# A change to a kernel

A Trainium2 kernel in raw Bass. Each change is traced through the code before it is run; then its result is given, and at the end why.

## The inputs

The reference program's inputs, by name, type and shape:

~~~text
x: float32 [12500, 256]
src: int32 [200000]
dst: int32 [200000]
edge_weight: float32 [200000]
L0_gnn_W: float32 [256, 256]
L0_gnn_b: float32 [256]
L0_gnn_W1: float32 [256, 256]
L0_gnn_b1: float32 [256]
L0_gnn_W2: float32 [256, 256]
L0_gnn_b2: float32 [256]
L0_mix_w_qkv: float32 [256, 768]
L0_mix_b_qkv: float32 [768]
L0_mix_kln_g: float32 [32]
L0_mix_kln_b: float32 [32]
L0_mix_vln_g: float32 [32]
L0_mix_vln_b: float32 [32]
L0_mix_w1: float32 [256, 256]
L0_mix_b1: float32 [256]
L0_mix_w2: float32 [256, 256]
L0_mix_b2: float32 [256]
L0_ffn_gamma: float32 [256]
L0_ffn_beta: float32 [256]
L0_ffn_Wr: float32 [256, 8]
L0_ffn_br: float32 [8]
L0_ffn_W1: float32 [8, 256, 512]
L0_ffn_b1: float32 [8, 512]
L0_ffn_W2: float32 [8, 512, 256]
L0_ffn_b2: float32 [8, 256]
~~~

## The kernel

This version passes the check below. Parts that the changes do not touch are left out, as marked.

~~~python
from contextlib import ExitStack
import concourse.bass as bass
from concourse import mybir
P = 128
N_NODES, D, N_EDGES = 12500, 256, 200000
HEADS, HEADC = 8, 32
N_EXPERTS, HIDDEN = 8, 512
EPS = 1e-5
DC = D // P
HC = HIDDEN // P
BLOCKS = -(-N_NODES // P)
assert BLOCKS % 2 == 0
NODES = BLOCKS * P
# ... lines 14 to 16 left out
STEP_TILES = 16
STEPS = 104
TILES = STEPS * STEP_TILES
# ... lines 20 to 23 left out
DST_BITS = 14
SPARE = 6
assert ((1 << DST_BITS) - NODES) % (SPARE * P) == 0 and NODES < 1 << DST_BITS and SPARE * D <= TILES
GRANULE_BITS = 3
GRANULE = 1 << GRANULE_BITS
LOT = 28
# ... lines 30 to 46 left out
SIDE = LOT // SIDES
# ... lines 48 to 53 left out
TOP = 2
X_UNROLL = 4
PARTS = (70, 28)
assert sum(PARTS) == BLOCKS
PART_FROM = (0, PARTS[0])
LOGIT_BLOCKS = -(-BLOCKS * N_EXPERTS // D)
assert PARTS[0] >= 2 * LOGIT_BLOCKS and LOGIT_BLOCKS % 2 == 0
GROUPS = len(PARTS) * N_EXPERTS
# ... lines 62 to 68 stand in the diff
DOWN = HC * D + D
PLACE_CHUNK = 14
assert all(n % PLACE_CHUNK == 0 for n in PARTS)
BACK = 7
TAIL = 4
BACK_CHUNKS, TAIL_CHUNKS = PARTS[0] // BACK, PARTS[1] // TAIL
assert BACK_CHUNKS * BACK == PARTS[0] and TAIL_CHUNKS * TAIL == PARTS[1] and BACK_CHUNKS % 2 == 0
F32, I32, BF16 = mybir.dt.float32, mybir.dt.int32, mybir.dt.bfloat16
# ... lines 77 to 79 left out
def start_after(eng, sem, count):
    if not isinstance(count, int) or count > 0:
        eng.wait_ge(sem, count)
class Shared:
    pass
def gps_layer(nc, A, out):
    with ExitStack() as whole:
# ... lines 87 to 97 left out
        k.sb = lambda name, shape, dt=F32, ctx=whole: ctx.enter_context(nc.sbuf_tensor(name, shape, dt))
        k.ps = lambda name, shape, ctx: ctx.enter_context(nc.psum_tensor(name, shape, F32))
        k.records, k.granules = [], []
        for r in range(2):
            records = nc.dram_tensor(f"records{r}", [P * TILES // GRANULE, 2 * GRANULE], F32).ap()
            k.granules.append(records)
            k.records.append(records.rearrange("g (r w) -> (g r) w", w=2))
        k.place_dram = nc.dram_tensor("place_dram", [2, LOTS, BLOCKS], BF16).ap()
        k.places_dram = nc.dram_tensor("places_dram", [STEPS, STEP_TILES], I32).ap()
        k.xn_dram = nc.dram_tensor("xn_dram", [NODES + AHEAD * P, D], F32).ap()
# ... lines 108 to 114 stand in the diff
        k.ident = k.sb("ident", [P, P])
        k.ones = k.sb("ones", [P, P])
        k.eps = k.sb("eps", [P, 1])
        k.arena = k.sb("arena", [P, 7 * DC * D])
        parts = iter(range(0, 7 * DC * D, DC * D))
        wide = lambda: k.arena[:, bass.ds(next(parts), DC * D)].rearrange("p (c n) -> p c n", c=DC)
        k.gcn_w = wide()
# ... lines 122 to 137 left out
        with ExitStack() as sums:
# ... lines 139 to 146 left out
            def naturals(eng, n, count):
                _, values = nc.values_load_multi_w_load_instructions(
# ... lines 149 to 170 left out
def sort_phases(k, ctx):
# ... lines 172 to 174 left out
    def lent(columns, dt=F32):
        s.taken += columns
        assert s.taken <= BLOCKS * D
        return room[:, s.taken - columns:s.taken].bitcast(dt)
    s.lent = lent
# ... lines 180 to 182 left out
    s.before = lent(LOT * P // 2, BF16).rearrange("p (c e) -> p c e", e=P)
# ... lines 184 to 200 left out
def setup(k, s):
    nc, A = k.nc, k.A
    with ExitStack() as ctx:
        sb = lambda name, shape, dt=F32: k.sb(name, shape, dt, ctx)
        lent = s.lent
# ... lines 206 to 208 left out
        zero = lent(TILES)
# ... lines 210 to 225 left out
        row_i = sb("row_i", [P, 1], I32)
        row = sb("row", [P, 1])
# ... lines 228 to 277 left out
        zero_made, zeroed = k.sem("zero_made"), k.sem("zeroed")
# ... lines 279 to 291 left out
        with nc.Block() as block:
            @block.sync
            def _(sp):
# ... lines 295 to 300 left out
                sp.wait_ge(zero_made, 1)
                for r in range(2):
                    for half in range(2):
# ... lines 304 to 309 stand in the diff
                sp.dma_start(k.xn_dram[NODES:, :].rearrange("(t p) d -> p t d", p=P), pad).then_inc(zeroed, 16)
                sp.wait_ge(rows_cast, 1)
                with nc.allow_non_contiguous_dma(reason="rows of 98 words, two for each lot"):
# ... lines 313 to 316 left out
                sp.wait_ge(places_ready, 1)
                sp.dma_start(k.places_dram, places_i[0:STEPS, :]).then_inc(places_out, 16)
                sp.wait_ge(places_out, 16)
# ... lines 320 to 326 stand in the diff
                    for to, b in ((gcn_b, A["gnn_b"]), (gcn_b1, A["gnn_b1"]), (k.mix_b1, A["mix_b1"])):
                        act.dma_start(to[:, :], col(b)).then_inc(small_in, 16)
                    act.dma_start(bqkv[:, :], A["b_qkv"].rearrange("(a n) -> a n", a=1)).then_inc(small_in, 16)
# ... lines 330 to 343 left out
                with act.Fori(0, LOTS // 4) as i:
                    for r in range(4):
                        act.wait_ge(hist_done, 4 * i + r + 1 + HIST_CREDIT)
                        act.activation(s.counts[0:CNT_ROWS, bass.ds(4 * i + r, 1), :],
                                       ps_cnt[r][0:CNT_ROWS, 0:BLOCKS].unsqueeze(1), ACT.Copy).then_inc(cnt_copied, 1)
                for w, to in enumerate((gcn_WT, k.wqT)):
                    act.wait_ge(wT_ready, w + 1)
                    act.activation(to[:, :, :], psW[:, :, 0:D], ACT.Copy).then_inc(wT_copied, 1)
                act.wait_ge(folded, 1)
                act.activation(k.gcn_w[:, :, :], psO[:, :].rearrange("p (c n) -> p c n", c=DC),
                               ACT.Copy).then_inc(fold_copied, 1)
                act.wait_ge(turned_done, 1)
                act.activation(place_rows[:, :, :],
                               ps_cnt[3][0:LOTS, 0:2 * P].rearrange("p (j b) -> p j b", j=2)[:, :, 0:BLOCKS],
                               ACT.Copy).then_inc(rows_cast, 1)
            @block.gpsimd
            def _(pool):
                pool.iota(iota_i[:, :], pattern=[[1, P]], base=0, channel_multiplier=0).then_inc(iota_made, 1)
                pool.iota(step_tile_i[:, :], pattern=[[1, STEP_TILES]], base=0,
                          channel_multiplier=STEP_TILES).then_inc(iota_made, 1)
                pool.iota(row_i[:, :], pattern=[[0, 1]], base=-2, channel_multiplier=1).then_inc(iota_made, 1)
                pool.iota(granule_i[:, :], pattern=[[1, GROUPS_OUT * P]], base=0, channel_multiplier=0).then_inc(iota_made, 1)
                pool.iota(granule_col_i[:, :], pattern=[[P, GROUPS_OUT]], base=NOWHERE // 2,
                          channel_multiplier=1).then_inc(iota_made, 1)
                pool.memset(zero, 0.0).then_inc(zero_made, 1)
# ... lines 369 to 375 left out
                pool.affine_select(out=k.ident[:, :], in_=k.ident[:, :], compare_op=ALU.not_equal, fill=1.0,
                                   base=0, pattern=[[-1, P]], channel_multiplier=1).then_inc(diag_made, 1)
                pool.affine_select(out=tri[:, :], in_=tri[:, :], compare_op=ALU.is_gt, fill=0.0,
                                   base=0, pattern=[[1, P]], channel_multiplier=-1).then_inc(diag_made, 1)
                pool.affine_select(out=k.valid[:, :], in_=k.valid[:, :], compare_op=ALU.is_ge, fill=0.0,
                                   base=N_NODES - 1, pattern=[[-P, BLOCKS]],
                                   channel_multiplier=-1).then_inc(diag_made, 1)
                pool.affine_select(out=differ[:, :], in_=differ[:, :], compare_op=ALU.not_equal, fill=1.0,
                                   base=0, pattern=[[-1, P]], channel_multiplier=1).then_inc(diag_made, 1)
                pool.wait_ge(diag_made, 4)
                pool.affine_select(out=differ[:, :], in_=differ[:, :], compare_op=ALU.not_equal, fill=-1.0,
                                   base=1, pattern=[[-1, P]], channel_multiplier=1).then_inc(diag_made, 1)
            @block.vector
            def _(dve):
# ... lines 390 to 410 left out
                dve.tensor_copy(row[:, :], row_i[:, :]).then_inc(const_cast, 1)
# ... lines 412 to 415 left out
                dve.tensor_scalar(is_block[:, :], row[:, :], float(BLOCKS - 2), None, ALU.is_lt).then_inc(const_cast, 1)
                dve.tensor_scalar(s.before[0:CNT_ROWS, :, :],
                                  k.iota_row[0:CNT_ROWS, 0:LOT].unsqueeze(2).to_broadcast([CNT_ROWS, LOT, P]),
                                  row[0:CNT_ROWS, :], None, ALU.is_gt).then_inc(const_cast, 1)
# ... lines 420 to 424 left out
                dve.tensor_scalar(tmp_i, src, P - 1, 14, ALU.bitwise_and, ALU.logical_shift_left).then_inc(piece_done, 1)
                dve.wait_ge(piece_done, 1)
                dve.tensor_copy(s.pieces[:, 0, :], tmp_i).then_inc(piece_done, 1)
                dve.tensor_scalar(block_i, dst, (P - 1) << 7, None, ALU.bitwise_and).then_inc(piece_done, 1)
                dve.wait_ge(piece_done, 3)
                dve.tensor_copy(s.pieces[:, 1, :], block_i).then_inc(piece_done, 1)
                dve.tensor_scalar(tmp_i, dst, P - 1, None, ALU.bitwise_and).then_inc(piece_done, 1)
# ... lines 432 to 442 left out
                dve.tensor_scalar(edges_i[:, :], upto[:, LOTS - 1:LOTS], float(P - 1), None, ALU.add).then_inc(offs, 1)
# ... lines 444 to 447 left out
                dve.tensor_scalar(odd_i[:, :], ahead_i[:, :], GRANULE - 1, None, ALU.bitwise_and).then_inc(offs, 1)
# ... lines 449 to 461 left out
                dve.tensor_scalar(run3_i[:, :], run_i[:, :], float(GRANULE - 1), None, ALU.add).then_inc(offs, 1)
# ... lines 463 to 610 left out
    ctx = ExitStack()
    with ctx:
        sb = lambda name, shape, dt=F32: k.sb(name, shape, dt, ctx)
# ... lines 614 to 627 left out
        lane2 = sb("sort_lane2", [P, LOT, 2], BF16)
# ... lines 629 to 821 left out
def degrees_rows_table(k):
    nc, A = k.nc, k.A
    TRIPS = TILES // P
    GROUP = P // 2
# ... lines 826 to 836 left out
    HIGH, LOW = P // 32, 32
    EW_PIECES = 3
    WIDE = EW_PIECES * HIGH
    HALF_BANK = GROUP // 2
    READY = [BLOCKS * P * j // TILES_USED for j in range(TRIPS)] + [BLOCKS]
    assert TRIPS * P == TILES and HALF_BANK * WIDE <= 512 and HEAD + 1 == LEAD and LEAD + 3 < NORMS <= GROUPS_T + LEAD
    assert all(READY[j + 1] <= NORM * (2 * j + 2 + LEAD) for j in range(TRIPS))
    with ExitStack() as ctx:
        sb = lambda name, shape, dt=F32: k.sb(name, shape, dt, ctx)
        lent = k.acc[:, BLOCKS - 2 * TRIPS:, :].rearrange("p (r g) w -> p r g w", r=2)
# ... lines 847 to 867 left out
        of_block = sb("rows_of_block", [P, 2, BLOCKS])
        at_high = sb("rows_at_high", [P, GROUP, HIGH], BF16)
        at_low = sb("rows_at_low", [P, 2, GROUP, LOW], BF16)
        weighted = sb("rows_weighted", [P, 2, GROUP, EW_PIECES, HIGH], BF16)
# ... lines 872 to 910 left out
        ready = lambda j: range(READY[j], READY[j + 1])
# ... lines 912 to 920 left out
        with nc.Block() as block:
# ... lines 922 to 1214 left out
            def _(pe):
# ... lines 1216 to 1235 left out
                for g in range(GROUPS_T + 2):
                    r = g % 2
                    if g < GROUPS_T:
# ... lines 1239 to 1241 left out
                        for t in range(GROUP):
                            at = t % HALF_BANK * WIDE
# ... lines 1244 to 1266 left out
def gather_and_mix(k):
# ... lines 1268 to 1276 left out
    SLOT = STEP_TILES // 2
    WIDE = P + 1
    with ExitStack() as ctx:
        sb = lambda name, shape, dt=F32: k.sb(name, shape, dt, ctx)
        idx = sb("idx", [P, 2, STEP_TILES], I32)
# ... lines 1282 to 1291 left out
        zeros = sb("zeros2", [P, 512])
# ... lines 1293 to 1325 left out
        two = lambda bank: bank.rearrange("p (c n) -> p c n", c=2)
# ... lines 1327 to 1329 left out
        xl = two(kv[:, :, :, :].rearrange("p u c n -> p (u c n)")[:, 0:2 * D])
        pair_xT = xn[:, :, :].rearrange("p (u h) d -> p u h d", u=2)
        both = range(2)
        got = [k.sem(f"row_in{t}") for t in range(STEP_TILES)]
# ... lines 1334 to 1337 left out
        rows_out, x1_out, consts_in = k.sem("rows_out"), k.sem("x1_out"), k.sem("consts_in")
# ... lines 1339 to 1341 left out
        (idx_done, loci_done, loc_done, ewt_done, gather_held) = (
            k.sem(name) for name in "idx_done loci_done loc_done ewt_done gather_held".split())
# ... lines 1344 to 1346 left out
        (mask_made, kv_step, kvT_done, B_done, B_copied, M_done, mix_ready) = (
            k.sem(name) for name in "mask_made kv_step kvT_done B_done B_copied M_done mix_ready".split())
# ... lines 1349 to 1354 left out
        by_node = lambda a: a.rearrange("(p t) d -> p t d", p=P)
# ... lines 1356 to 1384 left out
        with nc.Block() as block:
            @block.sync
            def _(sp):
# ... lines 1388 to 1393 left out
                with sp.Fori(0, FULL) as j:
                    for q in range(LOOKAHEAD):
                        m = LOOKAHEAD * j + q
                        sp.wait_ge(k_turned, m + 1)
                        sp.dma_start(xn[:, q:q + 1, :],
                                     by_block(k.xn_dram)[:, bass.ds(m + LOOKAHEAD, 1), :]).then_inc(in_xn[q], 16)
# ... lines 1400 to 1405 left out
                def load_turned(i, u):
                    sp.dma_start(pair_xT[:, u, :, :], by_node(k.xT_dram)[:, bass.ds(2 * i, 2), :]).then_inc(in_xT[u], 16)
                def load_skip(i, u):
                    sp.dma_start(skip[:, u, :, :], by_node(k.skip_dram)[:, bass.ds(2 * i, 2), :]).then_inc(in_skip[u], 16)
                def put_x1(i):
# ... lines 1411 to 1417 stand in the diff
                def serve(i, u, more):
                    if more:
                        sp.wait_ge(mix_hid, i + 1)
# ... lines 1421 to 1431 left out
                sp.wait_ge(rows_out, 16 * PAIRS)
                sp.wait_ge(x1_out, 16 * PAIRS)
            @block.gpsimd
            def _(pool):
# ... lines 1436 to 1440 left out
                def gather_step(n, h):
                    pool.wait_ge(idx_done, n + 1)
                    for t in range(STEP_TILES):
# ... lines 1444 to 1446 left out
                        pool.indirect_dma_start(
                            out=rows[:, t, :], out_offset=None, in_=k.table,
                            in_offset=bass.IndirectOffsetOnAxis(idx[:, h, t:t + 1], 0)).then_inc(got[t], 16)
# ... lines 1450 to 1455 left out
            def _(act):
# ... lines 1457 to 1466 left out
                def deviations(m):
                    act.wait_ge(k_ss, m + 1)
                    start_after(act, k_rs, m)
                    act.activation(sd[:, :], ss[:, :], ACT.Sqrt, bias=k.eps[:, :],
                                   scale=1.0 / HEADC).then_inc(k_sd, 1)
                def aggregated(n, i):
# ... lines 1473 to 1475 left out
                    for h in both:
                        act.activation(h7[:, h:h + 1, :], k.acc[:, bass.ds(2 * i + h, 1), :], ACT.Copy,
                                       scale=k.dinv[:, bass.ds(2 * i + h, 1)]).then_inc(h7_done, 1)
# ... lines 1479 to 1483 left out
                def transposed(i):
                    act.wait_ge(h7T_done, i + 1)
                    start_after(act, gcn_hid, i)
                    act.activation(h7T, ps_T, ACT.Copy).then_inc(h7T_copied, 1)
# ... lines 1488 to 1492 left out
                def deviation(i):
                    act.wait_ge(mv_done, 2 * i + 2)
                    start_after(act, rstd_done, i)
                    act.activation(std[:, :], mv[:, :, 1], ACT.Sqrt, bias=eps2[:, :], scale=1.0 + EPS).then_inc(std_done, 1)
# ... lines 1497 to 1536 left out
            def _(dve):
                dve.memset(eps2[:, :], EPS * EPS).then_inc(eps2_made, 1)
                dve.memset(zeros[:, :], 0.0).then_inc(kv_consts, 1)
                dve.memset(kv[:, :, :, P:], 1.0).then_inc(kv_consts, 1)
                def unpack(h, n):
                    now = k.recs[:, bass.ds(n * STEP_TILES, STEP_TILES), :]
                    dve.tensor_scalar(idx[:, h, :], now[:, :, 0], (1 << DST_BITS) - 1, None,
                                      ALU.bitwise_and).then_inc(idx_done, 1)
                    dve.tensor_scalar(loc_i[:, h, :], now[:, :, 0], DST_BITS, None,
                                      ALU.logical_shift_right).then_inc(loci_done, 1)
# ... lines 1547 to 1549 left out
                def make_pick(h, t):
                    made = dve.tensor_scalar(pick[:, h, t, :], k.iota_row[:, :], loc[:, h, t:t + 1], ewt[:, h, t:t + 1],
# ... lines 1552 to 1554 left out
                def places_of(n):
                    _, places = nc.values_load_multi_w_load_instructions(
# ... lines 1557 to 1661 left out
                def step(n, h, mode, base, q, turn):
# ... lines 1663 to 1670 left out
                    for t in range(STEP_TILES):
                        make_pick(1 - h, t)
                        half, at = t // SLOT, t % SLOT
# ... lines 1674 to 1699 left out
            def _(pe):
# ... lines 1701 to 1786 left out
                def turn_rows(i):
                    pe.wait_ge(xl_done, 2 * i + 2)
                    start_after(pe, lgb_done, i)
                    turn_pair(ps_f, xl).then_inc(f_done, 1)
# ... lines 1791 to 1812 left out
                def step(n, h, mode, base, q, turns):
# ... lines 1814 to 1817 left out
                    for t in range(STEP_TILES):
                        pe.wait_ge(got[t], 16 * (n + 1))
# ... lines 1820 to 1828 left out
                        half, at = t // SLOT, t % SLOT
# ... lines 1830 to 1846 left out
def route(k):
    nc = k.nc
    with ExitStack() as ctx:
        sb = lambda name, shape, dt=F32: k.sb(name, shape, dt, ctx)
# ... lines 1851 to 1858 left out
        free = k.acc[:, LOGIT_BLOCKS:PARTS[0], :].rearrange("p t d -> p (t d)")
        SLOT = 2 * TOP
        halves = range(len(PARTS))
        size = N_EXPERTS * TOP * BLOCKS
        keep, count = (k.arena[:, n * size:(n + 1) * size] for n in range(2))
        def of_part(t, f):
            begin = N_EXPERTS * TOP * PART_FROM[f]
# ... lines 1866 to 1872 left out
        base = sb("base4", [P, GROUPS])
# ... lines 1874 to 1877 left out
        tile_no_i = sb("tile_no_i", [P, X_TILES], I32)
        tile_no = sb("tile_no", [P, X_TILES], BF16)
        lane_no = sb("lane_no", [P, P], BF16)
        tile_of_i = sb("tile_of_i", [P, 2], I32)
        tile_of = sb("tile_of", [P, 2])
# ... lines 1883 to 1923 stand in the diff
        by_row = lambda f, j: of_part(hit, f).rearrange("p e (j b) -> p e j b", j=TOP)[:, :, j, :].rearrange("p e b -> p b e")
        by_group = lambda t, f: t[:, f * N_EXPERTS:(f + 1) * N_EXPERTS].unsqueeze(2).to_broadcast(
# ... lines 1926 to 1932 stand in the diff
            def _(sp):
                for e in range(N_EXPERTS):
# ... lines 1935 to 1939 left out
                        sp.dma_start(b1, k.A["b1"][e].rearrange("(c p) -> p c", p=P)).then_inc(k.weights_in, 16)
            @block.scalar
# ... lines 1942 to 1952 stand in the diff
                for f in halves:
                    pool.memset(of_part(keep, f)[:, :, 1:], 1.0).then_inc(made, 1)
# ... lines 1955 to 1966 stand in the diff
                pool.memset(powers[:, :, :], 0.0).then_inc(powers_made, 1)
                for u in range(X_UNROLL + 1):
                    pool.wait_ge(powers_made, 1 + 2 * u)
                    for h in range(2):
                        pool.affine_select(out=powers[:, h, :], in_=powers[:, h, :], compare_op=ALU.not_equal,
                                           fill=float(GROUPS ** u), base=P * h - u, pattern=[[-X_UNROLL, X_TRIPS]],
                                           channel_multiplier=1).then_inc(powers_made, 1)
            @block.vector
            def _(dve):
                steps = [0]
                def after_last(op):
                    op.then_inc(step, 1)
                    steps[0] += 1
                    dve.wait_ge(step, steps[0])
                after_last(dve.tensor_scalar(rev[:, :], k.iota_row[:, 0:N_EXPERTS], -1.0, float(N_EXPERTS), ALU.mult, ALU.add))
                rev_all = rev[:, :].unsqueeze(1).to_broadcast(shape)
                for j in range(TOP):
# ... lines 1984 to 1987 left out
                    for f in halves:
                        after_last(dve.tensor_tensor(by_row(f, j), of_half(rev_all, f), of_half(per_row(first[:, :]), f), ALU.is_equal))
                        if j + 1 < TOP:
                            after_last(dve.scalar_tensor_tensor(out=of_half(logits, f), in0=by_row(f, j), scalar=LOWEST,
                                                                in1=of_half(logits, f), op0=ALU.mult, op1=ALU.add))
                dve.tensor_tensor(gap[:, :], best[:, 1, :], best[:, 0, :], ALU.subtract).then_inc(gap_done, 1)
# ... lines 1994 to 2002 stand in the diff
                after_last(dve.tensor_scalar(den[:, :], e2[:, :], 1.0, None, ALU.add))
                after_last(dve.reciprocal(k.gate_w[:, 0, :], den[:, :]))
                after_last(dve.tensor_tensor(k.gate_w[:, 1, :], k.gate_w[:, 0, :], e2[:, :], ALU.mult))
# ... lines 2006 to 2008 left out
                after_last(dve.tensor_scalar(total_i[:, 0:E], early, float(P - 1), None, ALU.add))
                after_last(dve.tensor_tensor(total_i[:, E:], total_i[:, 0:E], late, ALU.add))
                after_last(dve.tensor_scalar(tiles_i[:, :], total_i[:, :], 7, None, ALU.arith_shift_right))
                after_last(dve.tensor_copy(tiles[:, :], tiles_i[:, :]))
# ... lines 2013 to 2019 stand in the diff
                for f in halves:
                    after_last(dve.scalar_tensor_tensor(out=base[:, f * E:(f + 1) * E], in0=tile_start[:, 0:E], scalar=float(P),
                                                        in1=ps_n[:, f * E:(f + 1) * E], op0=ALU.mult, op1=ALU.add))
                after_last(dve.tensor_tensor(base[:, E:], base[:, E:], early, ALU.add))
                after_last(dve.tensor_scalar(limit[:, :], tile_end[:, 0:E], float(P), None, ALU.mult))
                after_last(dve.scalar_tensor_tensor(out=beyond[:, :], in0=tile_start[:, E:], scalar=float(P), in1=limit[:, :],
# ... lines 2026 to 2030 left out
                after_last(dve.tensor_tensor(of_part(count, 1), of_part(count, 1), over, ALU.add))
                after_last(dve.tensor_tensor(count, count, hit[:, :], ALU.mult))
                for f in halves:
                    after_last(dve.tensor_reduce(place[:, TOP * PART_FROM[f]:TOP * (PART_FROM[f] + PARTS[f])],
                                                 of_part(count, f).rearrange("p e i -> p i e"), AX.X, ALU.add))
                pos = pos_i
# ... lines 2037 to 2085 stand in the diff
                pe.wait_ge(made, ALL_MADE)
                for f in halves:
                    last = of_part(count, f)[:, :, TOP * PARTS[f] - 1]
                    pe.matmul(ps_n[:, f * N_EXPERTS:(f + 1) * N_EXPERTS], tri[:, :], last, start=True, stop=True)
                    total = pe.matmul(ps_n[:, GROUPS + f * N_EXPERTS:GROUPS + (f + 1) * N_EXPERTS], k.ones[:, :], last,
# ... lines 2091 to 2115 stand in the diff
        sb = lambda name, shape, dt=F32: k.sb(name, shape, dt, ctx)
        spans = iter(range(0, k.arena.shape[1], D))
        def room(slots, columns):
            taken = [next(spans) for _ in range(slots * columns // D)]
# ... lines 2120 to 2123 left out
        Y_RING = 4
# ... lines 2125 to 2128 left out
        idx = sb("idx5", [P, X_UNROLL, 1], I32)
        spot = sb("spot5", [P, Y_RING, 1], I32)
        BACK_ROWS = 1 + TOP
        behind = 2 * BACK_ROWS * BACK
        back = k.acc[:, 0:behind, :].rearrange("p (h r b) d -> p h r b d", h=2, r=BACK_ROWS)
        TAILS = (PARTS[0] - behind) // (TOP * TAIL)
# ... lines 2135 to 2141 stand in the diff
        (idx_done, x_done, xT_copied, up_copied, down_copied, hid_done, gelu_done, down_done, y_done,
         held) = (
            k.sem("tile_" + name) for name in (
                "idx_done x_done xT_copied up_copied down_copied hid_done gelu_done down_done y_done "
                "held").split())
        got = [k.sem(f"xrow_in{u}") for u in range(X_UNROLL)]
        y_out = [k.sem(f"y_out{j}") for j in range(Y_RING)]
# ... lines 2149 to 2182 left out
        with nc.Block() as block:
            @block.sync
            def _(sp):
# ... lines 2186 to 2197 left out
                for j in range(Y_RING):
                    sp.wait_ge(y_out[j], 16 * STORED)
# ... lines 2200 to 2208 left out
                for j in range(Y_RING):
                    sp.wait_ge(y_out[j], 16 * X_TILES // Y_RING)
                for c in range(TAIL_CHUNKS):
                    if c >= TAILS:
                        sp.wait_ge(tail_added, TOP * TAIL * (c - TAILS + 1))
                    at = PARTS[0] + c * TAIL
                    for j in range(TOP):
                        sp.dma_start(tails[:, c % TAILS, j, :, :], y_v[j][:, at:at + TAIL, :]).then_inc(tail_in[c], 16)
                for h in range(2):
                    sp.wait_ge(back_out[h], 16 * BACK * (BACK_CHUNKS // 2))
            @block.gpsimd
            def _(pool):
                def gather(t, u):
# ... lines 2222 to 2229 stand in the diff
                    pool.wait_ge(spots_done, t + 1)
# ... lines 2231 to 2238 stand in the diff
                trips(pool, body)
            @block.scalar
            def _(act):
                def transposed(t, slot):
                    act.wait_ge(x_done, t + 1)
                    start_after(act, hid_done, t - 1)
                    for c in range(DC):
                        act.activation(xT[:, slot, c * P:(c + 1) * P], ps_x[slot][:, c * P:(c + 1) * P], ACT.Identity,
                                       scale=k.gb[:, 0, c:c + 1], bias=k.gb[:, 1, c:c + 1]).then_inc(xT_copied, 1)
# ... lines 2248 to 2258 left out
                for c in range(TAIL_CHUNKS):
                    act.wait_ge(tail_added, TOP * TAIL * (c + 1))
                    for n in range(PARTS[0] + c * TAIL, PARTS[0] + (c + 1) * TAIL):
                        act.dma_start(out_v[:, bass.ds(k.natural(act, n), 1), :], k.acc[:, n:n + 1, :]).then_inc(tail_out, 16)
                act.wait_ge(tail_out, 16 * TAIL * TAIL_CHUNKS)
            @block.vector
            def _(dve):
                for u in range(X_UNROLL):
                    dve.tensor_copy(idx[:, u, :], ids[:, u, 0:1]).then_inc(idx_done, 1)
                dve.wait_ge(k.weights_in, 16 * N_WEIGHTS)
                def finish(t, u, uses):
# ... lines 2270 to 2273 left out
                    dve.tensor_copy(spot[:, u:u + 1, :], ids[:, bass.ds(t + X_UNROLL, 1), 1:2]).then_inc(spots_done, 1)
                def next_indices(t, u):
                    dve.wait_ge(x_done, t + 1)
                    dve.tensor_copy(idx[:, u:u + 1, :], ids[:, bass.ds(t + X_UNROLL, 1), 0:1]).then_inc(idx_done, 1)
                expert = [dve.snap(dve.value_load(k.expert_words[0:1, 0:1]) & (N_EXPERTS - 1))]
                dve.tensor_copy(up_now[:, 0:1, :], k.up_all[:, bass.ds(expert[0], 1), :]).then_inc(up_copied, 1)
                def body(t, u, i):
# ... lines 2281 to 2286 left out
                    dve.tensor_copy(down_now[:, slot:slot + 1, :], k.down_all[:, bass.ds(e[0], 1), :]).then_inc(down_copied, 1)
                    start_after(dve, gelu_done, HC * t)
                    dve.tensor_copy(up_now[:, 1 - slot:2 - slot, :], k.up_all[:, bass.ds(e[1], 1), :]).then_inc(up_copied, 1)
# ... lines 2290 to 2323 left out
            def _(pe):
                def turn(t, u, i):
                    pe.wait_ge(got[u], 16 * (i + 1))
# ... lines 2327 to 2363 left out
def kernel(**inputs):
# ... lines 2365 to 2367 left out
    def padded(a, n, fill):
# ... lines 2369 to 2386 left out
~~~

## The check

Each version is built for the chip and then run in the instruction-level simulator with its race detector on. The run must end, and the outputs must be finite and agree with the reference within bounds. A version can fail by a data race, a semaphore race, a deadlock, NaN or inf, wrong values, a read of memory that it has not written, or a refusal by the build. The simulator fills memory that was never written with NaN and refuses most reads of bytes that still belong to an earlier tile.

## Change 1, to the kernel above

~~~diff
--- before.py
+++ after.py
@@ -62,7 +62,9 @@
 FIRST_TILES = PARTS[0] * TOP + N_EXPERTS - 1
 SLOT_BITS = 14
 SLOT_ROWS = 1 << SLOT_BITS
-SKIPPED = 1 << 17
+ROW_STEP = 1 << 7
+FIRST_FIELD = 16
+assert P == ROW_STEP and FIRST_FIELD + BLOCKS <= ROW_STEP and P * ROW_STEP == SLOT_ROWS
 X_TILES = -(-(BLOCKS * TOP + N_EXPERTS - 1) // X_UNROLL) * X_UNROLL
 X_TRIPS = X_TILES // X_UNROLL
 UP = DC * HIDDEN + HC
@@ -108,7 +110,7 @@
         k.table = nc.dram_tensor("table", [1 << DST_BITS, D], F32).ap()
         k.skip_dram = nc.dram_tensor("skip_dram", [NODES, D], F32).ap()
         k.xT_dram = nc.dram_tensor("xT_dram", [NODES, D], F32).ap()
-        k.ffn_rows = nc.dram_tensor("ffn_rows", [NODES, D], F32).ap()
+        k.ffn_rows = nc.dram_tensor("ffn_rows", [SLOT_ROWS, D], F32).ap()
         k.x1_rows = nc.dram_tensor("x1_rows", [NODES, D], F32).ap()
         k.y_rows = nc.dram_tensor("y_rows", [TOP * SLOT_ROWS, D], F32).ap()
         k.iota_row = k.sb("iota_row", [P, P])
@@ -304,6 +306,7 @@
                         sp.dma_start(k.records[r].rearrange("(p t) w -> p (t w)", p=P)[:, half * TILES:(half + 1) * TILES],
                                      zero).then_inc(zeroed, 16)
                 spare = zero[:, 0:SPARE * D].rearrange("p (t d) -> p t d", d=D)
+                sp.dma_start(k.ffn_rows[0:1, :], zero[0:1, 0:D]).then_inc(zeroed, 16)
                 for at in range(NODES, 1 << DST_BITS, SPARE * P):
                     sp.dma_start(k.table[at:at + SPARE * P, :].rearrange("(t p) d -> p t d", p=P), spare).then_inc(zeroed, 16)
                 pad = zero[:, 0:AHEAD * D].rearrange("p (t d) -> p t d", d=D)
@@ -320,7 +323,7 @@
                 sp.dma_start(k.places[:, :], k.places_dram.rearrange("(o b) t -> o (b t)", o=1)).then_inc(places_in, 16)
                 sp.wait_ge(places_in, 16)
                 sp.wait_ge(place_in, 16)
-                sp.wait_ge(zeroed, 80 + 16 * len(range(NODES, 1 << DST_BITS, SPARE * P)))
+                sp.wait_ge(zeroed, 96 + 16 * len(range(NODES, 1 << DST_BITS, SPARE * P)))
             @block.scalar
             def _(act):
                 with nc.allow_non_contiguous_dma(reason="columns of a few hundred words"):
@@ -1411,7 +1414,7 @@
                     sp.dma_start(by_node(k.x1_rows)[:, bass.ds(2 * i, 2), :], k.acc[:, bass.ds(2 * i, 2), :]).then_inc(x1_out, 16)
                 def put_rows(i):
                     sp.wait_ge(xl_done, 2 * i + 2)
-                    sp.dma_start(by_node(k.ffn_rows)[:, bass.ds(2 * i, 2), :], xl).then_inc(rows_out, 16)
+                    sp.dma_start(by_node(k.ffn_rows)[:, bass.ds(2 * i + FIRST_FIELD, 2), :], xl).then_inc(rows_out, 16)
                 for u in both:
                     load_turned(u, u)
                     load_skip(u, u)
@@ -1883,41 +1886,40 @@
         tile_e = sb("tile_e", [P, 2])
         begun = sb("begun4", [P, 2, GROUPS - 1])
         powers = sb("powers4", [P, 2, X_TRIPS])
-        row_i = sb("row4_i", [P, 1], I32)
-        row = sb("row4", [P, 1])
-        entry_i = sb("entry_i", [P, TOP * BLOCKS, 2], I32)
+        FEW = 7
+        code_i = sb("code4_i", [P, BLOCKS // FEW], I32)
+        code = sb("code4", [P, TOP, BLOCKS // FEW])
         pos_i = free[:, 0:TOP * BLOCKS].bitcast(I32)
-        used, second, joint, plain = (free[:, 256 * n:256 * n + X_TILES] for n in range(1, 5))
-        FEW = 7
+        joint = free[:, 256:256 + X_TILES]
+        word = joint.bitcast(I32)
+        of_block, of_choice = (free[:, 256 * n:256 * n + X_TILES].bitcast(I32) for n in range(2, 4))
         SPANS = ((0, FIRST_TILES + FIRST_TILES % 2), (0, X_TILES))
         widest = max(end - start for start, end in SPANS)
         assert all((end - start) % 2 == 0 and end <= X_TILES <= 256 for start, end in SPANS) and all(n % FEW == 0 for n in PARTS)
-        CHUNKS_P = [(f, TOP * PART_FROM[f] + j * PARTS[f] + i) for f in halves for j in range(TOP)
-                    for i in range(0, PARTS[f], FEW)]
+        CHUNKS_P = [(f, TOP * PART_FROM[f] + j * PARTS[f] + i, j, (PART_FROM[f] + i) // FEW) for f in halves
+                    for j in range(TOP) for i in range(0, PARTS[f], FEW)]
         assert BLOCKS * TOP <= 256
         taken = [5 * 256]
         def lent(n):
             begin = taken[0]
             taken[0] += n // 2
             return free[:, begin:begin + n // 2].bitcast(BF16)
-        at_lane, at_lane_row, at_lane_entry = (
-            lent(2 * FEW * P).rearrange("p (m b l) -> p m b l", m=2, b=FEW) for _ in range(3))
+        at_lane, coded = (lent(2 * FEW * P).rearrange("p (m b l) -> p m b l", m=2, b=FEW) for _ in range(2))
         at_tile = lent(2 * FEW * widest).rearrange("p (m b l) -> p m b l", m=2, b=FEW)
-        zeros = lent(X_TILES)
-        entry2, lane2, tile2 = (lent(2 * TOP * BLOCKS).rearrange("p (n two) -> p n two", two=2) for _ in range(3))
+        zeros = lent(512)
+        lane2, tile2 = (lent(2 * TOP * BLOCKS).rearrange("p (n two) -> p n two", two=2) for _ in range(2))
         later = N_EXPERTS * TOP * PARTS[1]
         over = free[:, taken[0]:taken[0] + later].rearrange("p (e i) -> p e i", e=N_EXPERTS)
         assert taken[0] + later <= (PARTS[0] - LOGIT_BLOCKS) * D and len(PARTS) == 2
         ps_n = k.ps("ps4_n", [P, 512], ctx)
-        ps_row = k.ps("ps4_row", [P, 512], ctx)
-        ps_entry = k.ps("ps4_entry", [P, 512], ctx)
+        ps_code = [k.ps(f"ps4_code{c}", [P, 512], ctx) for c in range(-(-FEW // 2))]
         ps_word = k.ps("ps4_word", [P, 512], ctx)
-        of_row, of_entry = ps_row[:, 0:X_TILES], ps_entry[:, 0:X_TILES]
+        of_few = [ps_code[b // 2][:, b % 2 * 256:][:, 0:X_TILES] for b in range(FEW)]
         (step, gap_done, e2_done, tri_made, made, counted, prefix_done, routed, lane_made, tile_made, placed, powers_made,
-         all_placed, zeros_made, entry_weighted, row_weighted, ids_step, tile_counted, words_done, words_kept) = (
+         zeros_made, coded_done, ids_step, tile_counted, words_done, words_kept) = (
             k.sem("route_" + name) for name in (
                 "step gap_done e2_done tri_made made counted prefix_done routed lane_made tile_made placed powers_made "
-                "all_placed zeros_made entry_weighted row_weighted ids_step tile_counted words_done words_kept").split())
+                "zeros_made coded_done ids_step tile_counted words_done words_kept").split())
         shape = [P, BLOCKS, N_EXPERTS]
         per_row = lambda t: t.unsqueeze(2).to_broadcast(shape)
         of_half = lambda t, f: t[:, PART_FROM[f]:PART_FROM[f] + PARTS[f], :]
@@ -1926,7 +1928,8 @@
             [P, N_EXPERTS, TOP * PARTS[f]])
         logits = k.logits
         LOWEST = -3.0e38
-        ALL_MADE = 2 * len(PARTS) + 1 + 2 + TOP * len(PARTS) + 1
+        CODED = 4
+        ALL_MADE = 2 * len(PARTS) + 1 + 2 + 1
         twos = lambda a: a.rearrange("p (n two) -> p n two", two=2)
         with nc.Block() as block:
             @block.sync
@@ -1942,11 +1945,12 @@
             def _(act):
                 act.wait_ge(gap_done, 1)
                 act.activation(e2[:, :], gap[:, :], ACT.Exp).then_inc(e2_done, 1)
-                for n in range(len(CHUNKS_P)):
+                act.wait_ge(routed, CODED)
+                for n, (f, at, j, c) in enumerate(CHUNKS_P):
                     m = n % 2
                     act.wait_ge(lane_made, n + 1)
                     start_after(act, placed, n - 1)
-                    act.activation(at_lane_row[:, m, :, :], at_lane[:, m, :, :], ACT.Copy, scale=row[:, :]).then_inc(row_weighted, 1)
+                    act.activation(coded[:, m, :, :], at_lane[:, m, :, :], ACT.Copy, scale=code[:, j, c:c + 1]).then_inc(coded_done, 1)
             @block.gpsimd
             def _(pool):
                 pool.memset(tri[:, :], 1.0).then_inc(tri_made, 1)
@@ -1955,12 +1959,8 @@
                     pool.memset(of_part(keep, f)[:, :, 0:1], 0.0).then_inc(made, 1)
                 pool.iota(tile_no_i[:, :], pattern=[[1, X_TILES]], base=0, channel_multiplier=0).then_inc(made, 1)
                 pool.iota(tile_of_i[:, :], pattern=[[P, 2]], base=0, channel_multiplier=1).then_inc(made, 1)
-                pool.iota(row_i[:, :], pattern=[[0, 1]], base=1, channel_multiplier=1).then_inc(made, 1)
-                for f in halves:
-                    for j in range(TOP):
-                        begin = TOP * PART_FROM[f] + j * PARTS[f]
-                        pool.iota(entry_i[:, begin:begin + PARTS[f], :], pattern=[[1, PARTS[f]], [0, 2]],
-                                  base=PART_FROM[f] + j * BLOCKS, channel_multiplier=0).then_inc(made, 1)
+                pool.iota(code_i[:, :], pattern=[[FEW * ROW_STEP, BLOCKS // FEW]], base=FIRST_FIELD * ROW_STEP,
+                          channel_multiplier=1).then_inc(made, 1)
                 pool.wait_ge(tri_made, 1)
                 pool.affine_select(out=tri[:, :], in_=tri[:, :], compare_op=ALU.is_gt, fill=0.0,
                                    base=0, pattern=[[1, P]], channel_multiplier=-1).then_inc(made, 1)
@@ -1994,9 +1994,9 @@
                 dve.wait_ge(made, ALL_MADE)
                 dve.tensor_copy(tile_no[:, :], tile_no_i[:, :]).then_inc(routed, 1)
                 dve.tensor_copy(tile_of[:, :], tile_of_i[:, :]).then_inc(routed, 1)
-                dve.tensor_copy(row[:, :], row_i[:, :]).then_inc(routed, 1)
-                dve.tensor_copy(entry2[:, :, :], entry_i[:, :, :]).then_inc(routed, 1)
                 dve.tensor_copy(lane_no[:, :], k.iota_row[:, :]).then_inc(routed, 1)
+                after_last(dve.tensor_scalar(code[:, 0, :].bitcast(I32), code_i[:, :], 16, None, ALU.logical_shift_left))
+                dve.tensor_scalar(code[:, 1, :], code[:, 0, :], -1.0, None, ALU.mult).then_inc(routed, 1)
                 dve.memset(zeros[:, :], 0.0).then_inc(zeros_made, 1)
                 dve.tensor_tensor_scan(count, keep, hit[:, :], 0.0, ALU.mult, ALU.add).then_inc(counted, 1)
                 dve.wait_ge(e2_done, 1)
@@ -2013,7 +2013,7 @@
                 after_last(dve.tensor_tensor(tiles[:, E:], tiles[:, E:], tiles[:, 0:E], ALU.subtract))
                 after_last(dve.tensor_tensor_scan(tile_end[:, :], k.ones[:, 0:GROUPS], tiles[:, :], 0.0, ALU.mult, ALU.add))
                 after_last(dve.tensor_tensor(tile_start[:, :], tile_end[:, :], tiles[:, :], ALU.subtract))
-                dve.wait_ge(routed, 5)
+                dve.wait_ge(routed, 4)
                 for h in range(2):
                     dve.tensor_scalar(begun[:, h, :], tile_start[:, 1:], tile_of[:, h:h + 1], 0.0, ALU.is_le, ALU.add,
                                       accum_out=tile_e[:, h:h + 1]).then_inc(tile_counted, 1)
@@ -2037,49 +2037,44 @@
                 after_last(dve.tensor_scalar(pos, place, -1.0, None, ALU.add))
                 dve.tensor_scalar(lane_i, pos, P - 1, None, ALU.bitwise_and).then_inc(routed, 1)
                 dve.tensor_scalar(tile_i[:, :], pos, 7, None, ALU.logical_shift_right).then_inc(routed, 1)
-                dve.wait_ge(routed, 7)
+                dve.wait_ge(routed, 6)
                 in_two = lambda a: a.unsqueeze(2).to_broadcast([P, TOP * BLOCKS, 2])
                 dve.tensor_copy(lane2[:, :, :], in_two(lane_i)).then_inc(routed, 1)
                 dve.tensor_copy(tile2[:, :, :], in_two(tile_i[:, :])).then_inc(routed, 1)
-                dve.wait_ge(routed, 9)
-                for n, (f, at) in enumerate(CHUNKS_P):
+                dve.wait_ge(routed, 8)
+                for n, (f, at, j, c) in enumerate(CHUNKS_P):
                     m, (start, end) = n % 2, SPANS[f]
                     wide = [P, FEW, P // 2, 2]
                     narrow = [P, FEW, (end - start) // 2, 2]
                     by_lane = lambda t: t[:, m, :, :].rearrange("p b (l two) -> p b l two", two=2)
                     of_entries = lambda t, shape: t[:, at:at + FEW, :].unsqueeze(2).to_broadcast(shape)
-                    start_after(dve, row_weighted, n - 1)
+                    start_after(dve, coded_done, n - 1)
                     dve.tensor_tensor(by_lane(at_lane), twos(lane_no[:, :]).unsqueeze(1).to_broadcast(wide),
                                       of_entries(lane2, wide), ALU.is_equal).then_inc(lane_made, 1)
                     start_after(dve, placed, n - 1)
                     dve.tensor_tensor(at_tile[:, m, :, 0:end - start].rearrange("p b (l two) -> p b l two", two=2),
                                       twos(tile_no[:, start:end]).unsqueeze(1).to_broadcast(narrow),
                                       of_entries(tile2, narrow), ALU.is_equal).then_inc(tile_made, 1)
-                    dve.wait_ge(lane_made, n + 1)
-                    dve.tensor_tensor(by_lane(at_lane_entry), by_lane(at_lane), of_entries(entry2, wide),
-                                      ALU.mult).then_inc(entry_weighted, 1)
                 gather_id, scatter_id = k.ids[:, 0:X_TILES, 0], k.ids[:, X_UNROLL:, 1]
                 dve.memset(k.ids[:, X_TILES:, 0], 0).then_inc(routed, 1)
                 dve.memset(k.ids[:, 0:X_UNROLL, 1], 0).then_inc(routed, 1)
                 dve.wait_ge(words_done, 1)
                 dve.tensor_copy(k.expert_words[0:1, :], ps_word[0:1, 0:X_TRIPS]).then_inc(words_kept, 1)
-                dve.wait_ge(all_placed, 1)
-                dve.tensor_scalar(second, of_entry, float(BLOCKS), None, ALU.is_ge).then_inc(ids_step, 1)
-                dve.tensor_copy(plain, of_entry).then_inc(ids_step, 1)
-                dve.tensor_scalar(used, of_row, 0.5, float(SKIPPED), ALU.is_lt, ALU.mult).then_inc(ids_step, 1)
+                for b in range(FEW):
+                    dve.wait_ge(placed, len(CHUNKS_P))
+                    if b == 0:
+                        after_last(dve.tensor_copy(joint, of_few[b]))
+                    else:
+                        after_last(dve.scalar_tensor_tensor(out=joint, in0=of_few[b], scalar=float(1 << b), in1=joint,
+                                                            op0=ALU.mult, op1=ALU.add))
+                dve.tensor_scalar(gather_id, word, 16 - 7, (P - 1) * ROW_STEP, ALU.logical_shift_right, ALU.bitwise_and).then_inc(ids_step, 1)
+                dve.tensor_scalar(of_block, word, 23, ROW_STEP - 1, ALU.logical_shift_right, ALU.bitwise_and).then_inc(ids_step, 1)
+                dve.tensor_scalar(of_choice, word, 31 - SLOT_BITS, SLOT_ROWS, ALU.logical_shift_right,
+                                  ALU.bitwise_and).then_inc(ids_step, 1)
                 dve.wait_ge(ids_step, 2)
-                dve.scalar_tensor_tensor(out=joint, in0=of_row, scalar=float(BLOCKS), in1=plain, op0=ALU.mult,
-                                         op1=ALU.add).then_inc(ids_step, 1)
+                dve.tensor_tensor(gather_id, gather_id, of_block, ALU.add).then_inc(ids_step, 1)
                 dve.wait_ge(ids_step, 4)
-                dve.scalar_tensor_tensor(out=plain, in0=second, scalar=-float(BLOCKS), in1=joint, op0=ALU.mult,
-                                         op1=ALU.add).then_inc(ids_step, 1)
-                dve.wait_ge(ids_step, 5)
-                dve.tensor_scalar(gather_id, plain, -float(BLOCKS), 0.0, ALU.add, ALU.max).then_inc(ids_step, 1)
-                dve.scalar_tensor_tensor(out=joint, in0=second, scalar=float(SLOT_ROWS), in1=plain, op0=ALU.mult,
-                                         op1=ALU.add).then_inc(ids_step, 1)
-                dve.wait_ge(ids_step, 7)
-                dve.scalar_tensor_tensor(out=scatter_id, in0=joint, scalar=-float(BLOCKS), in1=used, op0=ALU.add,
-                                         op1=ALU.add).then_inc(ids_step, 1)
+                dve.tensor_tensor(scatter_id, gather_id, of_choice, ALU.add).then_inc(ids_step, 1)
             @block.tensor
             def _(pe):
                 pe.wait_ge(counted, 1)
@@ -2091,25 +2086,21 @@
                                       start=True, stop=True)
                 total.then_inc(prefix_done, 1)
                 pe.wait_ge(zeros_made, 1)
-                for bank in (of_row, of_entry):
-                    pe.matmul(bank, zeros[:, 0:P], zeros[:, :], start=True, stop=False, skip_group_check=True)
+                for bank in ps_code:
+                    pe.matmul(bank[:, :], zeros[:, 0:P], zeros[:, :], start=True, stop=False, skip_group_check=True)
                 pe.wait_ge(tile_counted, 2)
                 pe.wait_ge(powers_made, 1 + 2 * (X_UNROLL + 1))
                 for h in range(2):
                     last = pe.matmul(ps_word[0:1, 0:X_TRIPS], tile_e[:, h:h + 1], powers[:, h, :], start=(h == 0), stop=(h == 1))
                 last.then_inc(words_done, 1)
-                for n, (f, at) in enumerate(CHUNKS_P):
+                for n, (f, at, j, c) in enumerate(CHUNKS_P):
                     m, (start, end) = n % 2, SPANS[f]
                     pe.wait_ge(tile_made, n + 1)
-                    for weighted, ready, bank in ((at_lane_row, row_weighted, of_row), (at_lane_entry, entry_weighted, of_entry)):
-                        pe.wait_ge(ready, n + 1)
-                        for b in range(FEW):
-                            last = pe.matmul(bank[:, start:end], weighted[:, m, b, :], at_tile[:, m, b, 0:end - start],
-                                             start=False, stop=False, skip_group_check=True)
+                    pe.wait_ge(coded_done, n + 1)
+                    for b in range(FEW):
+                        last = pe.matmul(of_few[b][:, start:end], coded[:, m, b, :], at_tile[:, m, b, 0:end - start],
+                                         start=False, stop=n + 1 == len(CHUNKS_P), skip_group_check=True)
                     last.then_inc(placed, 1)
-                for bank in (of_row, of_entry):
-                    last = pe.matmul(bank, zeros[:, 0:P], zeros[:, :], start=False, stop=True, skip_group_check=True)
-                last.then_inc(all_placed, 1)
 def experts(k):
     nc, A = k.nc, k.A
     with ExitStack() as ctx:
@@ -2135,7 +2126,8 @@
         tails = k.acc[:, behind:behind + TAILS * TOP * TAIL, :].rearrange("p (h r b) d -> p h r b d", h=TAILS, r=TOP)
         out_v = k.out.rearrange("(t p) d -> p t d", p=P)
         x1_v = k.x1_rows.rearrange("(p t) d -> p t d", p=P)
-        y_v = [k.y_rows[j * SLOT_ROWS:j * SLOT_ROWS + NODES, :].rearrange("(p t) d -> p t d", p=P) for j in range(TOP)]
+        y_v = [k.y_rows[j * SLOT_ROWS:(j + 1) * SLOT_ROWS, :].rearrange("(p t) d -> p t d", p=P)[:, FIRST_FIELD:FIRST_FIELD + BLOCKS, :]
+               for j in range(TOP)]
         ps_x = [k.ps(f"ps5_x{j}", [P, 512], ctx) for j in range(2)]
         ps_h = [k.ps(f"ps5_h{j}", [P, 512], ctx) for j in range(2)]
         ps_y = [k.ps(f"ps5_y{j}", [P, 512], ctx) for j in range(2)]
@@ -2222,8 +2214,7 @@
                     pool.wait_ge(idx_done, t + 1)
                     pool.sem_inc(held, 1)
                     pool.indirect_dma_start(out=xrow[:, u, :], out_offset=None, in_=k.ffn_rows,
-                                            in_offset=bass.IndirectOffsetOnAxis(idx[:, u, 0:1], 0),
-                                            bounds_check=NODES - 1, oob_is_err=False).then_inc(got[u], 16)
+                                            in_offset=bass.IndirectOffsetOnAxis(idx[:, u, 0:1], 0)).then_inc(got[u], 16)
                 def body(t, u, i):
                     if not (isinstance(t, int) and t + 1 + X_UNROLL >= X_TILES):
                         gather(t + 1 + X_UNROLL, (u + 1) % X_UNROLL)
@@ -2231,8 +2222,7 @@
                     pool.wait_ge(y_done, t + 1)
                     pool.sem_inc(held, 1)
                     pool.indirect_dma_start(out=k.y_rows, out_offset=bass.IndirectOffsetOnAxis(spot[:, u, 0:1], 0),
-                                            in_=y[:, u, :], in_offset=None, bounds_check=TOP * SLOT_ROWS - 1,
-                                            oob_is_err=False).then_inc(y_out[u], 16)
+                                            in_=y[:, u, :], in_offset=None).then_inc(y_out[u], 16)
                 for u in range(X_UNROLL):
                     gather(u, u)
                 gather(X_UNROLL, 0)
~~~

### Trace

1. Hunks in order.
- Constants: `SKIPPED` goes. `ROW_STEP` = 128 and `FIRST_FIELD` = 16 arrive; 16 + 98 = 114 ≤ 128 and 128·128 = 16384 = `SLOT_ROWS`.
- `k.ffn_rows` grows from 12544 to 16384 rows.
- `setup`: a zero DMA to row 0 of `ffn_rows`; the final `zeroed` wait goes from 80 to 96 plus the table part.
- `put_rows`: fields are offset by 16.
- `route` buffers: `row`, `entry_i`, `entry2` and two lane buffers go; `code_i`, `code`, `coded` and a wider `zeros` come. Two PSUM accumulators become four banks `ps_code`.
- `ALL_MADE`, `CODED`, the ACT loop, the Pool iota, the DVE casts, `routed` waits, id decoding and PE loop change.
- `experts`: `y_v` is re-indexed, and gather and scatter lose their bounds checks.

2. Encoding. `code_i[p,c] = 2048 + 896c + p`, c = 0..13. Shifted left by 16, p occupies bits 16–22 and the exponent field is 16 + 7c. At c = 13 the field is 107, a normal number. The low 16 bits are zero, so the value is exact in bf16. `code[:, 1, :]` flips bit 31.
ACT multiplies a 0/1 mask by this scale, exactly. Each (lane, tile) slot belongs to at most one entry, so each matmul sum has one nonzero term. Multiplying by `float(1 << b)`, b = 0..6, raises the field to 16 + 7c + b, at most 113. No rounding or overflow occurs.

3. Decoding. `16 - 7` = 9 moves p to bits 7–13, mask 16256. Shift 23 with mask 127 gives 16 + block. Shift 17 with mask 16384 takes the sign. For p = 127, block 97, choice 1: gather = 16256 + 113 = 16369, scatter = 32753 < 32768. The Trainium skill's VectorE page says integer arithmetic is exact only below 2^24; these adds stay far below. An empty slot gives word 0, hence gather 0 and scatter 0. Even a negative zero would give scatter 16384, also field 0. The declaration of `k.ids` is left out; it already received ids and an integer memset.

4. `made`: four `keep` memsets, iotas for `tile_no_i`, `tile_of_i` and `code_i`, one `affine_select`: 8. `ALL_MADE` = 4 + 1 + 2 + 1 = 8. The count matches.

5. `routed`: `tile_no` 1, `tile_of` 2, `lane_no` 3, `code[:, 1, :]` 4. The shift that writes `code[:, 0, :]` is in `after_last`, so DVE waits on `step` before the negation. ACT's `wait_ge(routed, CODED)` with 4 therefore covers both halves. DVE waits follow: 4, plus lane and tile words 6, plus pairs 8. Could ACT block DVE? ACT needs `gap_done`, raised earlier, and raises `e2_done` before the new wait; no cycle exists.

6. Chunk loop, 28 chunks. n = 0: no reuse waits; PE needs `tile_made` 1 and `coded_done` 1. n = 2, m = 0: DVE rewrites `at_lane` after `coded_done` ≥ 1, so chunk 0's ACT read has finished; ACT rewrites `coded` after `placed` ≥ 1; `at_tile` has the same guard. n = 27 waits for 26, which is chunk 25's end, the last user of slot 1. The removed `lane_made` wait on DVE belonged to the removed multiply.

7. PSUM. The four start matmuls write 512 columns each from `zeros` of 512 bf16 columns: one full 2 KiB bank, bits set, data zero. Later matmuls with `start=False` add, as the skill's PSUM page describes for set bits. `of_few[6]` sits in bank 3 at column 0; every slice stays within 0..203 or 256..459. The last chunk spans 0..204, so all read columns get `stop`. DVE reads only after `placed` reaches 28, the last matmul of the last chunk, so no bank collision remains. `route` now holds six banks; `experts` shows at least six itself, so six is available unless a left-out line in `route` opens more.

8. Final DVE chain. Each `joint` update goes through `after_last`; each has one PSUM input. `ids_step`: three increments, wait 2 covers `gather_id` and `of_block`, the in-place add makes 4, and wait 4 covers it and `of_choice` before `scatter_id`. `joint` occupies 256..459, `of_block` 512..715, `of_choice` 768..971, below 1280. Lent space ends at 1280 + 1792 + 1428 + 256 + 392 = 5148, plus 448 = 5596, below 66·256 and less than before.

9. Is gather row 0 ever unwritten? `put_rows` writes fields 16..113 only, so row 0 depends on the new DMA from `zero[0:1, 0:D]`, issued after `zero_made`. `zeroed`: four record DMAs, row 0 and `xn_dram` padding make 6·16 = 96, plus the table DMAs. The SP wait equals the total and is held before `setup` ends. The prefetch ids beyond `X_TILES` are memset to 0, also row 0.

10. Layout. `by_node` on 16384 rows gives 128 fields per partition, row 128p + field, the same as the ids. `y_v` slices fields 16..113 of each choice half. Gather, scatter and read-back agree. Every field that the back and tail reads touch belongs to a routed entry.

11. Do empty slots now race on scatter row 0? Earlier they fell out of bounds and wrote nothing. Now all of them write `y_rows` row 0. `X_TILES` is 204 and at most 203 are used, so the last tile is wholly empty. Scatters of adjacent tiles signal different `y_out[u]`, and the Pool body shows only `idx_done`, `spots_done` and `y_done` waits between them, so writes to row 0 may overlap. The skill's DMA page says that repeated scatter indices leave one writer's data and that DMAs on one queue are not ordered. Does any read depend on it? `y_v` starts at field 16, so row 0 of either half is never read; values and finiteness are safe. Whether the detector resolves run-time row numbers and reports two writes to a dead row does not show in the printed lines. The base already overlaps up to four scatters into the same tensor, and reads part 0 of `y_rows` after only `STORED` uses, so a whole-tensor view of indirect writes is not what it applies. The suspicion stays open in that narrow form.

12. Weighing: encoding, counts, PSUM groups, buffer reuse and layouts all close. The riskiest new access is the common dump row 0; for values the slice `FIRST_FIELD:FIRST_FIELD + BLOCKS` closes it, since nothing reads that row. The remaining hazard is a reported write-write race there, possible rather than certain. A pass is forecast, with a data race as the main alternative.

Verdict before the run: it passes the check (chance of passing: 68 in 100).

### Result

The version failed with a data race.

~~~text
RaceCondition: Single-core race (core 0)
WRITE(y_rows) without proper synchronization with prior op WRITE(y_rows) that updates y_out0 to 816, but this WRITE only waited on y_out0 >= 800 since its last clear or decrement (1856 increments before that are not counted). Both are SDMA packets (numbered per (queue, engine) ring, over the whole run, in the order their producers registered them): prior is packets on SWDGE queue 0 (qPoolDynamic) engines 7,8,9,10,11,12,13,14,15 (#2348 on engine 0); current is packets on SWDGE queue 0 (qPoolDynamic) engines 0,1,2,3,4,5,6,7,8,9,10,11,12,13,14,15 (#2349 on engine 0): the two DMAs spray these byte [cut]
Prior Instruction I-13404 :  PL DMACopy out=[dt.float32@y_rows_set:[[256, 32768], [1, 256]]] in=[dt.float32@arena_set+2560:[[3584, 128], [1, 256]], dt.int32@spot5_set:[[4, 128], [1, 1]], R[Pool_last_index_13402]] queue=qPoolDynamic mode=Copy oob_is_err=True cce_op=AluOpType.bypass single_packet=False ant_dge_precooked=False  update:S[y_out0]+=16
Current Instruction I-13410 :  PL DMACopy out=[dt.float32@y_rows_set:[[256, 32768], [1, 256]]] in=[dt.float32@arena_set+2816:[[3584, 128], [1, 256]], dt.int32@spot5_set+1:[[4, 128], [1, 1]], R[Pool_last_index_13408]] queue=qPoolDynamic mode=Copy oob_is_err=True cce_op=AluOpType.bypass single_packet=False ant_dge_precooked=False  update:S[y_out1]+=16
~~~

## Trying a fix

Step 11 found it: I-13404 (`y_out0` to 816, the 51st use) and I-13410 both send empty slots, word 0, to `y_rows` row 0, while only 800 was awaited. The unbounded scatter set it off. Empty slots need an out-of-range id and the bounds check.

~~~diff
--- before.py
+++ after.py
@@ -63,4 +63,5 @@
 SLOT_BITS = 14
 SLOT_ROWS = 1 << SLOT_BITS
+SKIPPED = 1 << 17
 ROW_STEP = 1 << 7
 FIRST_FIELD = 16
@@ -1893,5 +1894,5 @@
         joint = free[:, 256:256 + X_TILES]
         word = joint.bitcast(I32)
-        of_block, of_choice = (free[:, 256 * n:256 * n + X_TILES].bitcast(I32) for n in range(2, 4))
+        of_block, of_choice, skipped = (free[:, 256 * n:256 * n + X_TILES].bitcast(I32) for n in range(2, 5))
         SPANS = ((0, FIRST_TILES + FIRST_TILES % 2), (0, X_TILES))
         widest = max(end - start for start, end in SPANS)
@@ -2072,7 +2073,9 @@
                 dve.tensor_scalar(of_choice, word, 31 - SLOT_BITS, SLOT_ROWS, ALU.logical_shift_right,
                                   ALU.bitwise_and).then_inc(ids_step, 1)
-                dve.wait_ge(ids_step, 2)
+                dve.tensor_scalar(skipped, joint, 0.0, float(SKIPPED), ALU.is_equal, ALU.mult).then_inc(ids_step, 1)
+                dve.wait_ge(ids_step, 4)
                 dve.tensor_tensor(gather_id, gather_id, of_block, ALU.add).then_inc(ids_step, 1)
-                dve.wait_ge(ids_step, 4)
+                dve.tensor_tensor(of_choice, of_choice, skipped, ALU.add).then_inc(ids_step, 1)
+                dve.wait_ge(ids_step, 6)
                 dve.tensor_tensor(scatter_id, gather_id, of_choice, ALU.add).then_inc(ids_step, 1)
             @block.tensor
@@ -2223,5 +2226,6 @@
                     pool.sem_inc(held, 1)
                     pool.indirect_dma_start(out=k.y_rows, out_offset=bass.IndirectOffsetOnAxis(spot[:, u, 0:1], 0),
-                                            in_=y[:, u, :], in_offset=None).then_inc(y_out[u], 16)
+                                            in_=y[:, u, :], in_offset=None, bounds_check=TOP * SLOT_ROWS - 1,
+                                            oob_is_err=False).then_inc(y_out[u], 16)
                 for u in range(X_UNROLL):
                     gather(u, u)
~~~

Only an empty slot has `joint` equal to 0, so its scatter id becomes 131072, beyond 32767, and writes nothing, while routed rows stay distinct. `skipped` takes columns 1024 to 1227, below 1280. Waits 4 and 6 cover four decodes and two adds; all sums are exact. Empty gathers still only read the zeroed row 0. The remaining risk is a later fault in the new `y_v` reads or in the decoded values, which the race hid. Chance of passing: 88 in 100.

The patched version passed the check.

The run confirms that no reported fault remains; it was not run on a chip. The patch cures the fault: empty slots write nothing. "The unbounded scatter set it off" is half true: row 0 is in range, so the check alone would drop nothing without the `SKIPPED` term. Given up are the two-term scatter id and the scatter without a `bounds_check` argument; the gather stays without one. The first add now waits for four decodes where it reads two.

## Why change 1 failed

The deciding rule comes from the Trainium skill's DMA page: being on one queue does not order the writes of two DMAs; waiting on a completion semaphore does. Before the change, `used` added `SKIPPED` to the id of an empty slot, and `bounds_check` with `oob_is_err=False` then dropped its write. The change took both parts away.

By the printed lines a chip would not be harmed by this pair: `y_v` starts at `FIRST_FIELD`, so no printed read touches row 0 (not run).

The trace in hindsight. Step 11 reached the mechanism: it noted that writes to row 0 "may overlap". Step 12 rightly let "nothing reads that row" close the values only. Its error was to call a reported race "possible rather than certain" and still forecast a pass: two unordered writes to the same bytes are a data race whether or not anyone reads them.

Step 11 also argued from the base's overlapping scatters that the checker takes no whole-tensor view. Those scatters wrote distinct rows, so the argument leaves row-level tracking, under which a shared row is exactly what is reported.

The wholly empty last tile was correctly counted (at most 203 of 204 used). The counts `made` 8, `zeroed` 96 and the lent total 5596 hold, and the patched version passed with all three unchanged.

To carry over. When a change gives unused lanes of several indirect scatters a common in-range row in place of a dropped out-of-bounds one, look for a completion wait between any two of those scatters that write it. A row that nobody reads still counts as a write-write race to this checker.
